# A change to a kernel

A Trainium2 kernel in raw Bass. Each change is traced through the code before it is run; then its result is given, and at the end why.

## The reference

~~~python
import numpy as np
import jax
import jax.numpy as jnp
def _softmax(x, axis=-1):
    return jax.nn.softmax(x, axis=axis)
def _gelu(x):
    return jax.nn.gelu(x, approximate=True)
def _silu(x):
    return jax.nn.silu(x)
def _sigmoid(x):
    return jax.nn.sigmoid(x)
def _layernorm(x, axis=-1, eps=1e-05):
    m = jnp.mean(x, axis=axis, keepdims=True)
    v = jnp.var(x, axis=axis, keepdims=True)
    return (x - m) / jnp.sqrt(v + eps)
def _scatter_add(tgt, idx, src, axis=0):
    return tgt.at[idx].add(src)
def _segment_sum(src, seg, n):
    return jax.ops.segment_sum(src, seg, n)
kernel_name = 'mk_adj_preln_d1_adj_r2_ef0f2d'
def setup_inputs(seed: int=0):
    np.random.seed(seed)
    _w = jnp.asarray
    def _rec_inputs():
        import jax
        import jax.numpy as jnp
        _gk = jax.random.key(seed)
        x = -0.0005207 + 1.001 * jax.random.normal(jax.random.fold_in(_gk, 1), (8192, 128), jnp.float32)
        _w = (1.0 + jnp.arange(8192, dtype=jnp.float32)) ** (-0.5)
        _w = _w / _w.mean()
        _pij = jnp.clip(0.000244141 * _w[:, None] * _w[None, :], 0.0, 1.0)
        _a = jax.random.uniform(jax.random.fold_in(_gk, 2), (8192, 8192)) < _pij
        _a = jnp.logical_or(_a, jnp.eye(8192, dtype=bool))
        _af = _a.astype(jnp.float32)
        _af = _af * jax.random.uniform(jax.random.fold_in(_gk, 3), (8192, 8192), jnp.float32, 0.05, 1)
        adj = _af
        return (x, adj)
    x, adj = _rec_inputs()
    def _L0_gnn_setup():
        import jax, jax.numpy as jnp
        import numpy as np
        ALPHA = 0.1
        N, F = (8192, 128)
        key = jax.random.key(seed)
        k1, k2, k3 = jax.random.split(key, 3)
        x = jax.random.normal(k1, (N, F), dtype=jnp.float32)
        adj = jax.random.uniform(k2, (N, N), dtype=jnp.float32)
        h = jax.random.normal(k3, (N, F), dtype=jnp.float32)
        return {'x': x, 'adj': adj, 'h': h}
    _L0_gnn_all = _L0_gnn_setup()
    _L0_gnn_in = {k: v for k, v in _L0_gnn_all.items() if k in ('h',)}
    del _L0_gnn_all
    return {'x': x, 'adj': adj, 'L0_gnn_h': _L0_gnn_in['h']}
def reference(x, adj, L0_gnn_h):
    import jax
    import jax.numpy as jnp
    def _L0_gnn_ref(x, adj, h):
        import jax, jax.numpy as jnp
        import numpy as np
        ALPHA = 0.1
        N, F = (8192, 128)
        return (1.0 - ALPHA) * (adj @ x) + ALPHA * h
    h = jnp.maximum(_layernorm(x, axis=-1), 0.0)
    x = x + _L0_gnn_ref(h, adj, L0_gnn_h)
    return x
_drawn_inputs = setup_inputs
def setup_inputs(seed=0):
    import zlib
    import numpy as np
    out = dict(_drawn_inputs(seed))
    spreads = {}
    factors = {}
    for name, (base, spread) in spreads.items():
        noise = np.random.default_rng([zlib.crc32(name.encode()), seed]).standard_normal(out[name].shape)
        drawn = base * np.exp(spread * noise) if base else spread * noise
        out[name] = jnp.asarray(drawn.astype(out[name].dtype))
    for name, factor in factors.items():
        out[name] = (out[name] * factor).astype(out[name].dtype)
    return out
~~~

## The kernel

This version passes the check below. Lines that stand in the diff are not repeated here, as marked.

~~~python
from contextlib import ExitStack
import concourse.bass as bass
from concourse import mybir
F32 = mybir.dt.float32
F32R = mybir.dt.float32r
ALU = mybir.AluOpType
ACT = mybir.ActivationFunctionType
ALPHA = 0.1
EPS = 1e-05
P = 128
BM = 512
TILES_U = 4
SPLIT = (3, 3)
TILES_G = TILES_U * len(SPLIT)
SPLIT_G = sum(SPLIT)
FIRST = 10
RING = 8
# ... lines 18 to 23 stand in the diff
    GROUPS, F = x_t.shape[0], x_t.shape[1]
    BLOCKS, UNITS = adj_t.shape[0], adj_t.shape[1]
    KT = GROUPS * TILES_G
    BT = BM // P
    LAPS = UNITS // RING
# ... lines 29 to 38 stand in the diff
        def sb(name, shape, dt=F32):
            return ctx.enter_context(nc.sbuf_tensor(name, shape, dt))
        def sem(name):
            return ctx.enter_context(nc.semaphore(name))
        x_sb = sb("x_sb", [P, X_RING * TILES_G, P])
        plain_h = sb("plain_h", [P, KT - N_ALL, F])
        h1_sb = sb("h1_sb", [P, N_ALL, F], F32R)
        h2_sb = sb("h2_sb", [P, N_ALL, F], F32R)
        e_sb = sb("e_sb", [P, N_ALL, F], F32R)
        adj_sb = sb("adj_sb", [P, RING, TILES_U, BM])
        early_h = sb("early_h", [P, EARLY * SPLIT_G, F])
        a1_sb = sb("a1_sb", [P, SLOTS, N_SPLIT, BM], F32R)
        a2_sb = sb("a2_sb", [P, SLOTS, N_SPLIT, BM], F32R)
        d_sb = sb("d_sb", [P, SLOTS, N_SPLIT, BM], F32R)
        base_sb = sb("base_sb", [P, BM])
        xrow_sb = sb("xrow_sb", [P, BM])
        out_sb = sb("out_sb", [P, BM])
# ... lines 56 to 62 stand in the diff
        within = sb("within", [P, TILES_G])
        var = sb("var", [P, TILES_G])
        std = sb("std", [P, TILES_G])
# ... lines 66 to 80 stand in the diff
        identity_ready = sem("identity_ready")
# ... lines 82 to 87 stand in the diff
        scale_ready = sem("scale_ready")
        h_ready = sem("h_ready")
# ... lines 90 to 105 stand in the diff
        @block.sync
        def _(sp):
            def load_x(g):
                if g >= X_RING:
                    sp.wait_ge(rows_ready, (g - X_RING + 1) * (TILES_G // BT))
                at = g % X_RING * TILES_G
                sp.dma_start(x_sb[:, at:at + TILES_G, :], x_t[g]).then_inc(x_loaded[g], 16)
            def load_unit(i, u):
                sp.dma_start(adj_sb[:, u % RING, :, :], adj_t[i, u]).then_inc(adj_loaded[u % RING], 16)
            def load_base(i, group, half):
                sp.dma_start(base_sb[:, :], h_t[i]).then_inc(base_loaded, 16)
                sp.dma_start(xrow_sb[:, :], x_t[group, :, half * BM:(half + 1) * BM]).then_inc(base_loaded, 16)
# ... lines 118 to 134 stand in the diff
                load_unit(i, u)
                if u == RING + 4:
# ... lines 137 to 152 stand in the diff
        def _(pool):
            nc.gpsimd.memset(identity[:, :], 0.0).then_inc(cleared, 1)
            pool.wait_ge(cleared, 1)
            nc.gpsimd.affine_select(out=identity[:, :], in_=identity[:, :], compare_op=ALU.not_equal, fill=1.0,
                                    base=0, pattern=[[-1, P]], channel_multiplier=1).then_inc(identity_ready, 1)
            for g in range(GROUPS):
                pool.wait_ge(e_ready, g + 1)
                part = e_sb[:, g * SPLIT_G:(g + 1) * SPLIT_G, :]
                nc.gpsimd.tensor_scalar(part, part.bitcast(F32), HALF, 1.0, ALU.mult, ALU.mult).then_inc(h_split, 1)
            def trailing_parts(i, u):
                s = u % SLOTS
                pool.wait_ge(a1_ready, split_units(i, u) + 1)
                if not (isinstance(i, int) and i == 0 and u < FIRST + SLOTS):
# ... lines 166 to 430 stand in the diff
    from concourse.bass_utils import run_bass_kernel_spmd
    x, adj, h = (np.asarray(a) for a in (x, adj, L0_gnn_h))
    N, F = x.shape
    blocks, units = N // BM, N // (P * TILES_U)
    def transposed(a, rows):
        return np.ascontiguousarray(a.reshape(-1, rows, F).transpose(0, 2, 1))
    arrays = {
        "adj_t": np.ascontiguousarray(adj.reshape(blocks, BM, units, TILES_U, P).transpose(0, 2, 4, 3, 1)),
        "x_t": transposed(x, TILES_G * P),
        "h_t": transposed(h, BM),
    }
    nc = bacc.Bacc("TRN2", target_bir_lowering=False, num_devices=1,
                   dynamic_dma_scratch_size=1024)
    args = [nc.dram_tensor(name, a.shape, F32, kind="ExternalInput").ap() for name, a in arrays.items()]
    out = nc.dram_tensor("out_t", (blocks, F, BM), F32, kind="ExternalOutput").ap()
    gnn_layer(nc, *args, out)
    r = run_bass_kernel_spmd(nc, [arrays], core_ids=[0])
    return np.ascontiguousarray(r.results[0]["out_t"].transpose(0, 2, 1).reshape(N, F))
~~~

## The check

Each version is built for the chip and then run in the instruction-level simulator with its race detector on. The run must end, and the outputs must be finite and agree with the reference within bounds. A version can fail by a data race, a semaphore race, a deadlock, NaN or inf, wrong values, a read of memory that it has not written, or a refusal by the build. The simulator fills memory that was never written with NaN and refuses most reads of bytes that still belong to an earlier tile.

## Change 1, to the kernel above

~~~diff
--- before.py
+++ after.py
@@ -18,6 +18,7 @@
 EARLY = 4
 X_RING = 4
 SLOTS = 2
+ROWS = 3
 HALF = 4096.0
 BELOW = 1.0 - 2.0 ** -13
 def gnn_layer(nc, adj_t, x_t, h_t, out_t):
@@ -29,10 +30,8 @@
     N_SPLIT = SPLIT[0]
     N_ALL = UNITS * N_SPLIT
     assert F == P and UNITS * TILES_U == KT and BLOCKS * BT == KT and UNITS % RING == 0 and UNITS % len(SPLIT) == 0
-    assert SPLIT[0] == SPLIT[1] == TILES_U - 1 and N_SPLIT == 3
-    assert FIRST % SLOTS == 0 and BLOCKS % 2 == 0 and TILES_G * P == 2 * BM
-    def block_of(pair, odd):
-        return pair * 2 + (1 if odd else 2)
+    assert SPLIT[0] == SPLIT[1] == TILES_U - 1 and N_SPLIT == 3 and TILES_G == 2 * BT
+    assert FIRST % SLOTS == 0 and BLOCKS % 2 == 0 and TILES_G * P == 2 * BM and FIRST >= GROUPS
     def split_units(i, u):
         return i * UNITS + (u - FIRST)
     with ExitStack() as ctx:
@@ -56,7 +55,7 @@
         identity = sb("identity", [P, P])
         stats = sb("stats", [P, TILES_G, 6])
         mean2 = sb("mean2", [P, TILES_G])
-        shift = sb("shift", [P, TILES_G])
+        shift = sb("shift", [P, 2, TILES_G])
         gap = sb("gap", [P, TILES_G])
         gap2 = sb("gap2", [P, TILES_G])
         spread = sb("spread", [P, TILES_G])
@@ -66,15 +65,15 @@
         rough = sb("rough", [P, TILES_G])
         square = sb("square", [P, TILES_G])
         error = sb("error", [P, TILES_G])
-        rstd = sb("rstd", [P, TILES_G])
-        large = ctx.enter_context(nc.psum_tensor("large", [P, 2, BM], F32))
+        rstd = sb("rstd", [P, 2, TILES_G])
+        large = ctx.enter_context(nc.psum_tensor("large", [P, BM], F32))
         small = ctx.enter_context(nc.psum_tensor("small", [P, BM], F32))
-        lead = ctx.enter_context(nc.psum_tensor("lead", [P, 5, BM], F32R))
+        lead = ctx.enter_context(nc.psum_tensor("lead", [P, SLOTS * N_SPLIT, BM], F32R))
         def rows(g, k):
-            return lead[:, bass.ds(g % 2 * 2 + k // BT, 1), k % BT * F:(k % BT + 1) * F].bitcast(F32)
+            return lead[:, g % ROWS * 2 + k // BT, k % BT * F:(k % BT + 1) * F].bitcast(F32)
         begin_loaded = sem("begin_loaded")
+        begin_adj = sem("begin_adj")
         x_loaded = [sem(f"x_loaded{g}") for g in range(GROUPS)]
-        end_loaded = sem("end_loaded")
         adj_loaded = [sem(f"adj_loaded{j}") for j in range(RING)]
         rows_ready = sem("rows_ready")
         cleared = sem("cleared")
@@ -82,6 +81,7 @@
         base_loaded = sem("base_loaded")
         unit_used = sem("unit_used")
         ln_step = sem("ln_step")
+        stats_ready = sem("stats_ready")
         var_ready = sem("var_ready")
         std_ready = sem("std_ready")
         rstd_ready = sem("rstd_ready")
@@ -90,16 +90,16 @@
         h1_ready = sem("h1_ready")
         e_ready = sem("e_ready")
         h_split = sem("h_split")
+        lead_ready = sem("lead_ready")
         a1_ready = sem("a1_ready")
         a1_used = sem("a1_used")
-        lead01_ready = sem("lead01_ready")
-        lead2_ready = sem("lead2_ready")
         a2_dve = sem("a2_dve")
         a2_pool = sem("a2_pool")
         d_ready = sem("d_ready")
-        end_small_ready = sem("end_small_ready")
-        small_taken = sem("small_taken")
+        d_used = sem("d_used")
+        base_scaled = sem("base_scaled")
         base_summed = sem("base_summed")
+        large_taken = sem("large_taken")
         out_ready = sem("out_ready")
         stored = sem("stored")
         block = ctx.enter_context(nc.Block())
@@ -118,17 +118,20 @@
             def store(i):
                 sp.wait_ge(out_ready, i)
                 sp.dma_start(out_t[i - 1], out_sb[:, :]).then_inc(stored, 16)
-            x_ahead = {0: [2], 1: [3], 2: [4], 3: [5], 4: [6], 6: [7]}
             half = TILES_G // 2
             sp.dma_start(x_sb[:, 0:half, :], x_t[0, :, 0:half * P]).then_inc(begin_loaded, 16)
             sp.dma_start(x_sb[:, half:TILES_G, :], x_t[0, :, half * P:TILES_G * P]).then_inc(x_loaded[0], 16)
+            half = TILES_U // 2
+            sp.dma_start(adj_sb[:, 0, 0:half, :], adj_t[0, 0, :, 0:half, :]).then_inc(begin_adj, 16)
             load_x(1)
-            for u in range(UNITS):
+            sp.dma_start(adj_sb[:, 0, half:TILES_U, :], adj_t[0, 0, :, half:TILES_U, :]).then_inc(adj_loaded[0], 16)
+            load_x(2)
+            for u in range(1, UNITS):
                 if u >= RING:
                     sp.wait_ge(unit_used, u - RING + 1)
                 load_unit(0, u)
-                for g in x_ahead.get(u, []):
-                    load_x(g)
+                if u + 2 < GROUPS:
+                    load_x(u + 2)
             load_base(0, 0, 0)
             def load_block_unit(i, u, group, half):
                 sp.wait_ge(unit_used, i * UNITS + (u - RING + 1))
@@ -137,16 +140,12 @@
                     store(i)
                     load_base(i, group, half)
             with sp.Fori(0, BLOCKS // 2 - 1) as pair:
-                for odd in (1, 0):
-                    for u in range(UNITS):
-                        load_block_unit(block_of(pair, odd), u, pair if odd else pair + 1, odd)
-            for u in range(UNITS - 1):
+                for u in range(UNITS):
+                    load_block_unit(pair * 2 + 1, u, pair, 1)
+                for u in range(UNITS):
+                    load_block_unit(pair * 2 + 2, u, pair + 1, 0)
+            for u in range(UNITS):
                 load_block_unit(BLOCKS - 1, u, GROUPS - 1, 1)
-            sp.wait_ge(unit_used, BLOCKS * UNITS - RING)
-            half = TILES_U // 2
-            for at, loaded in ((0, adj_loaded[(UNITS - 1) % RING]), (half, end_loaded)):
-                sp.dma_start(adj_sb[:, (UNITS - 1) % RING, at:at + half, :],
-                             adj_t[BLOCKS - 1, UNITS - 1, :, at:at + half, :]).then_inc(loaded, 16)
             store(BLOCKS)
             sp.wait_ge(stored, 16 * (BLOCKS + 1))
         @block.gpsimd
@@ -166,265 +165,276 @@
                     pool.wait_ge(unit_used, i * UNITS + (u - SLOTS + 1))
                 nc.gpsimd.tensor_tensor(a2_sb[:, s, 1:N_SPLIT, :], adj_sb[:, u % RING, 1:N_SPLIT, :],
                                         a1_sb[:, s, 1:N_SPLIT, :].bitcast(F32), ALU.subtract).then_inc(a2_pool, 1)
+            def base(i, u):
+                if u == 10:
+                    pool.wait_ge(base_loaded, i * 32 + 32)
+                    nc.gpsimd.tensor_scalar(base_sb[:, :], base_sb[:, :], ALPHA, 1.0,
+                                            ALU.mult, ALU.mult).then_inc(base_scaled, 1)
+                if u == 12:
+                    pool.wait_ge(base_scaled, i + 1)
+                    nc.gpsimd.tensor_tensor(base_sb[:, :], base_sb[:, :], xrow_sb[:, :],
+                                            ALU.add).then_inc(base_summed, 1)
             for u in range(FIRST, UNITS):
                 trailing_parts(0, u)
-            with pool.Fori(1, BLOCKS - 1) as i:
+                base(0, u)
+            with pool.Fori(1, BLOCKS) as i:
                 for u in range(UNITS):
                     trailing_parts(i, u)
-            for u in range(UNITS - 1):
-                trailing_parts(BLOCKS - 1, u)
+                    base(i, u)
         @block.tensor
         def _(pe):
             def turn(g):
                 pe.wait_ge(begin_loaded if g == 0 else x_loaded[g], 16)
-                if g >= 2:
-                    pe.wait_ge(h_ready, (g - 1) * TILES_G)
+                if g >= ROWS:
+                    pe.wait_ge(h_ready, (g - ROWS + 1) * TILES_G)
                 for k in range(TILES_G):
                     if g == 0 and k == TILES_G // 2:
                         pe.wait_ge(x_loaded[0], 16)
                     mm = nc.tensor.transpose(rows(g, k), x_sb[:, g % X_RING * TILES_G + k, :], identity[:, :])
                     if k % BT == BT - 1:
                         mm.then_inc(rows_ready, 1)
-            def stationary(u, k):
-                if k >= N_SPLIT:
-                    return plain_h[:, u * (TILES_U - N_SPLIT) + k - N_SPLIT, :]
-                return early_h[:, u * N_SPLIT % (EARLY * SPLIT_G) + k, :]
+            def early_products(u, k0=0, k1=TILES_U):
+                for k in range(k0, k1):
+                    pe.wait_ge(h_ready, u * TILES_U + k + 1)
+                    if k < N_SPLIT:
+                        tile = early_h[:, u * N_SPLIT % (EARLY * SPLIT_G) + k, :]
+                    else:
+                        tile = plain_h[:, u, :]
+                    mm = nc.tensor.matmul(large[:, :], tile, adj_sb[:, u % RING, k, :],
+                                          start=(u == 0 and k == 0), stop=False)
+                if k1 == TILES_U:
+                    mm.then_inc(unit_used, 1)
+            def plain_product(i, u):
+                pe.wait_ge(adj_loaded[u % RING], i * (16 * LAPS) + 16 * (u // RING + 1))
+                nc.tensor.matmul(large[:, :], plain_h[:, u, :], adj_sb[:, u % RING, N_SPLIT, :],
+                                 start=(u == 0), stop=False)
+            def cross_products(i, u):
+                pe.wait_ge(d_ready, split_units(i, u) + 1)
+                for k in range(N_SPLIT):
+                    mm = nc.tensor.matmul(large[:, :], e_sb[:, u * N_SPLIT + k, :], d_sb[:, u % SLOTS, k, :],
+                                          start=False, stop=(u == UNITS - 1 and k == N_SPLIT - 1))
+                mm.then_inc(d_used, 1)
             def leading_products(i, u, first):
                 pe.wait_ge(a1_ready, split_units(i, u) + 1)
                 for k in range(N_SPLIT):
                     mm = nc.tensor.matmul(small[:, :], h1_sb[:, u * N_SPLIT + k, :], a1_sb[:, u % SLOTS, k, :],
                                           start=(first and k == 0), stop=False)
                 mm.then_inc(a1_used, 1)
-            def trailing_products(i, u, last):
+            def trailing_products(i, u):
                 pe.wait_ge(a2_dve, split_units(i, u) + 1)
                 pe.wait_ge(a2_pool, split_units(i, u) + 1)
                 for k in range(N_SPLIT):
                     mm = nc.tensor.matmul(small[:, :], h2_sb[:, u * N_SPLIT + k, :], a2_sb[:, u % SLOTS, k, :],
-                                          start=False, stop=(last and k == N_SPLIT - 1))
-                return mm
-            def cross_products(i, odd, u, last):
-                pe.wait_ge(d_ready, split_units(i, u) + 1)
-                for k in range(N_SPLIT):
-                    mm = nc.tensor.matmul(large[:, odd, :], e_sb[:, u * N_SPLIT + k, :], d_sb[:, u % SLOTS, k, :],
-                                          start=False, stop=(last and k == N_SPLIT - 1))
-                return mm
-            def plain_products(odd, u, k0, k1=TILES_U):
-                for k in range(k0, k1):
-                    mm = nc.tensor.matmul(large[:, odd, :], stationary(u, k), adj_sb[:, u % RING, k, :],
-                                          start=(u == 0 and k == k0), stop=False)
-                return mm
-            def unit_plain(i, odd, u):
-                pe.wait_ge(adj_loaded[u % RING], i * (16 * LAPS) + 16 * (u // RING + 1))
-                plain_products(odd, u, N_SPLIT)
-            def unit_split(i, odd, u, first, last):
-                leading_products(i, u, first)
-                cross_products(i, odd, u, last)
-                trailing_products(i, u, last).then_inc(unit_used, 1)
-            def begin_block(i, odd):
-                unit_plain(i, odd, 0)
-                unit_plain(i, odd, 1)
-                pe.wait_ge(small_taken, i)
-                unit_split(i, odd, 0, True, False)
-                unit_split(i, odd, 1, False, False)
+                                          start=False, stop=(u == UNITS - 1 and k == N_SPLIT - 1))
+                mm.then_inc(unit_used, 1)
             pe.wait_ge(identity_ready, 1)
             turn(0)
+            pe.wait_ge(begin_adj, 16)
+            early_products(0, 0, TILES_U // 2)
             turn(1)
-            for u in range(UNITS):
-                if 2 <= u + 1 < GROUPS:
-                    turn(u + 1)
-                if u < FIRST:
-                    pe.wait_ge(adj_loaded[u % RING], 16 * (u // RING + 1))
-                    for k in range(TILES_U):
-                        pe.wait_ge(h_ready, u * TILES_U + k + 1)
-                        mm = nc.tensor.matmul(large[:, 0, :], stationary(u, k), adj_sb[:, u % RING, k, :],
-                                              start=(u == 0 and k == 0), stop=False)
-                    mm.then_inc(unit_used, 1)
-                else:
-                    if u % len(SPLIT) == 0:
-                        pe.wait_ge(h_split, u // len(SPLIT) + 1)
-                    unit_plain(0, 0, u)
-                    unit_split(0, 0, u, u == FIRST, u == UNITS - 1)
-            with pe.Fori(0, BLOCKS // 2 - 1) as pair:
-                for odd in (1, 0):
-                    i = block_of(pair, odd)
-                    begin_block(i, odd)
-                    for u in range(2, UNITS):
-                        unit_plain(i, odd, u)
-                        unit_split(i, odd, u, False, u == UNITS - 1)
-                    pe.wait_ge(out_ready, i)
-            i, u = BLOCKS - 1, UNITS - 1
-            begin_block(i, 1)
-            for j in range(2, UNITS - 2):
-                unit_plain(i, 1, j)
-                unit_split(i, 1, j, False, False)
-            unit_plain(i, 1, u - 1)
-            pe.wait_ge(adj_loaded[u % RING], i * (16 * LAPS) + 16 * (u // RING + 1))
-            plain_products(1, u, 0, TILES_U // 2)
-            leading_products(i, u - 1, False)
-            trailing_products(i, u - 1, True).then_inc(end_small_ready, 1)
-            pe.wait_ge(end_loaded, 16)
-            plain_products(1, u, TILES_U // 2).then_inc(unit_used, 1)
-            cross_products(i, 1, u - 1, True).then_inc(unit_used, 1)
+            pe.wait_ge(adj_loaded[0], 16)
+            early_products(0, TILES_U // 2)
+            turn(2)
+            for u in range(1, FIRST):
+                pe.wait_ge(adj_loaded[u % RING], 16)
+                early_products(u)
+                if u + 2 < GROUPS:
+                    turn(u + 2)
+            for u in range(FIRST, UNITS):
+                if u % len(SPLIT) == 0 or u == FIRST:
+                    pe.wait_ge(h_split, u // len(SPLIT) + 1)
+                plain_product(0, u)
+                cross_products(0, u)
+                leading_products(0, u, u == FIRST)
+                trailing_products(0, u)
+            with pe.Fori(1, BLOCKS) as i:
+                for u in range(UNITS):
+                    if u == 0:
+                        pe.wait_ge(large_taken, i)
+                    plain_product(i, u)
+                    cross_products(i, u)
+                    if u == 0:
+                        pe.wait_ge(out_ready, i)
+                    leading_products(i, u, u == 0)
+                    trailing_products(i, u)
         @block.scalar
         def _(act):
             def deviation(n, k0=0, k1=TILES_G):
                 act.wait_ge(var_ready, n + 1)
                 nc.scalar.activation(std[:, k0:k1], var[:, k0:k1], ACT.Sqrt).then_inc(std_ready, 1)
-            def normalise(g, n, tiles=range(TILES_G)):
-                act.wait_ge(scale_ready, n + 1)
-                for k in tiles:
+            def normalise(g, k0, k1):
+                for k in range(k0, k1):
                     j, t = k // TILES_U, k % TILES_U
                     if t < N_SPLIT:
-                        tile = early_h[:, bass.ds(g % EARLY * SPLIT_G + j * N_SPLIT + t, 1), :]
+                        tile = early_h[:, g % EARLY * SPLIT_G + j * N_SPLIT + t, :]
                     else:
-                        tile = plain_h[:, bass.ds(g * (TILES_G - SPLIT_G) + j, 1), :]
-                    nc.scalar.activation(tile, rows(g, k), ACT.Relu,
-                                         scale=rstd[:, k:k + 1], bias=shift[:, k:k + 1]).then_inc(h_ready, 1)
+                        tile = plain_h[:, g * (TILES_G - SPLIT_G) + j, :]
+                    nc.scalar.activation(tile, rows(g, k), ACT.Relu, scale=rstd[:, g % 2, k:k + 1],
+                                         bias=shift[:, g % 2, k:k + 1]).then_inc(h_ready, 1)
             def leading_h(g):
                 act.wait_ge(h_ready, g * TILES_G + TILES_G)
-                nc.scalar.activation(h1_sb[:, bass.ds(g * SPLIT_G, SPLIT_G), :],
-                                     early_h[:, bass.ds(g % EARLY * SPLIT_G, SPLIT_G), :], ACT.Copy,
+                nc.scalar.activation(h1_sb[:, g * SPLIT_G:(g + 1) * SPLIT_G, :],
+                                     early_h[:, g % EARLY * SPLIT_G:(g % EARLY + 1) * SPLIT_G, :], ACT.Copy,
                                      scale=BELOW / HALF).then_inc(h1_ready, 1)
             deviation(0, 0, BT)
-            normalise(0, 0, range(BT))
+            act.wait_ge(scale_ready, 1)
+            normalise(0, 0, BT)
             deviation(1, BT, TILES_G)
-            normalise(0, 1, range(BT, TILES_G))
-            with act.Fori(1, EARLY) as g:
-                deviation(g + 1)
-                leading_h(g - 1)
-                normalise(g, g + 1)
-            with act.Fori(EARLY, GROUPS) as g:
-                deviation(g + 1)
-                leading_h(g - 1)
-                act.wait_ge(unit_used, (g - EARLY + 1) * len(SPLIT))
-                normalise(g, g + 1)
-            leading_h(GROUPS - 1)
+            act.wait_ge(scale_ready, 2)
+            normalise(0, BT, TILES_G)
+            deviation(2)
+            leading_h(0)
+            for g in range(1, GROUPS):
+                if g >= EARLY:
+                    act.wait_ge(unit_used, (g - EARLY + 1) * len(SPLIT))
+                act.wait_ge(scale_ready, g + 2)
+                normalise(g, 0, TILES_G - 2)
+                if g < GROUPS - 1:
+                    deviation(g + 2)
+                normalise(g, TILES_G - 2, TILES_G)
+                leading_h(g)
             def leading_part(i, u):
                 s, count = u % SLOTS, split_units(i, u) + 1
-                begun = not (isinstance(i, int) and i == 0)
+                reused = not (isinstance(i, int) and i == 0 and u < FIRST + SLOTS)
                 act.wait_ge(adj_loaded[u % RING], i * (16 * LAPS) + 16 * (u // RING + 1))
-                if begun or u >= FIRST + SLOTS:
+                if reused:
+                    act.wait_ge(a2_dve, count - SLOTS)
+                nc.scalar.activation(lead[:, s * N_SPLIT:(s + 1) * N_SPLIT, :], adj_sb[:, u % RING, 0:N_SPLIT, :],
+                                     ACT.Copy, scale=BELOW).then_inc(lead_ready, 1)
+                if reused:
                     act.wait_ge(a1_used, count - SLOTS)
                     act.wait_ge(a2_pool, count - SLOTS)
                 nc.scalar.activation(a1_sb[:, s, :, :], adj_sb[:, u % RING, 0:N_SPLIT, :],
                                      ACT.Copy, scale=BELOW).then_inc(a1_ready, 1)
-                if begun or u >= FIRST + SLOTS:
-                    act.wait_ge(a2_dve, count - SLOTS)
-                nc.scalar.activation(lead[:, s * 2:s * 2 + 2, :], adj_sb[:, u % RING, 0:2, :],
-                                     ACT.Copy, scale=BELOW).then_inc(lead01_ready, 1)
-                if begun or u >= FIRST + 1:
-                    act.wait_ge(d_ready, count - 1)
-                nc.scalar.activation(lead[:, 4:5, :], adj_sb[:, u % RING, 2:3, :],
-                                     ACT.Copy, scale=BELOW).then_inc(lead2_ready, 1)
             for u in range(FIRST, UNITS):
                 leading_part(0, u)
-            with act.Fori(1, BLOCKS - 1) as i:
+            with act.Fori(1, BLOCKS) as i:
                 for u in range(UNITS):
                     leading_part(i, u)
-            for u in range(UNITS - 1):
-                leading_part(BLOCKS - 1, u)
         @block.vector
         def _(dve):
             dve.sem_inc(stored, 16)
-            def normalisation(g, n, k0=0, k1=TILES_G):
-                STEPS = 6
-                for k in range(k0, k1):
-                    if k % BT == 0:
-                        dve.wait_ge(rows_ready, g * (TILES_G // BT) + (k // BT + 1))
-                    last = nc.vector.bn_stats(stats[:, k, :], rows(g, k))
-                last.then_inc(ln_step, 1)
+            STEPS = 5
+            def statistics(g, k):
+                if k % BT == 0:
+                    dve.wait_ge(rows_ready, g * (TILES_G // BT) + (k // BT + 1))
+                done = nc.vector.bn_stats(stats[:, k, :], rows(g, k))
+                if k == TILES_G - 1 or (g == 0 and k == BT - 1):
+                    done.then_inc(stats_ready, 1)
+            def sums(n, k0=0, k1=TILES_G):
+                s = stats[:, k0:k1, :]
+                dve.wait_ge(stats_ready, n + 1)
+                nc.vector.tensor_tensor(gap[:, k0:k1], s[:, :, 1], s[:, :, 4], ALU.subtract)
+                nc.vector.tensor_tensor(spread[:, k0:k1], s[:, :, 2], s[:, :, 5], ALU.add)
+                nc.vector.tensor_tensor(mean2[:, k0:k1], s[:, :, 1], s[:, :, 4], ALU.add).then_inc(ln_step, 1)
+            def variance(n, k0=0, k1=TILES_G):
                 dve.wait_ge(ln_step, n * STEPS + 1)
-                nc.vector.tensor_tensor(gap[:, k0:k1], stats[:, k0:k1, 1], stats[:, k0:k1, 4], ALU.subtract)
-                nc.vector.tensor_tensor(spread[:, k0:k1], stats[:, k0:k1, 2], stats[:, k0:k1, 5], ALU.add)
-                nc.vector.tensor_tensor(mean2[:, k0:k1], stats[:, k0:k1, 1], stats[:, k0:k1, 4],
-                                        ALU.add).then_inc(ln_step, 1)
-                dve.wait_ge(ln_step, n * STEPS + 2)
                 nc.vector.tensor_scalar(within[:, k0:k1], spread[:, k0:k1], 1.0 / F, EPS, ALU.mult, ALU.add)
                 nc.vector.scalar_tensor_tensor(gap2[:, k0:k1], gap[:, k0:k1], 0.25, gap[:, k0:k1],
                                                ALU.mult, ALU.mult).then_inc(ln_step, 1)
-                dve.wait_ge(ln_step, n * STEPS + 3)
+                dve.wait_ge(ln_step, n * STEPS + 2)
                 nc.vector.tensor_tensor(var[:, k0:k1], within[:, k0:k1], gap2[:, k0:k1],
                                         ALU.add).then_inc(var_ready, 1)
+            def inverse(g, n, k0=0, k1=TILES_G):
+                ahead = 1 <= g < GROUPS - 1
                 dve.wait_ge(std_ready, n + 1)
                 nc.vector.reciprocal(rough[:, k0:k1], std[:, k0:k1]).then_inc(ln_step, 1)
-                dve.wait_ge(ln_step, n * STEPS + 4)
+                if ahead:
+                    statistics(g + 1, 0)
+                dve.wait_ge(ln_step, n * STEPS + 3)
                 nc.vector.tensor_tensor(square[:, k0:k1], rough[:, k0:k1], rough[:, k0:k1],
                                         ALU.mult).then_inc(ln_step, 1)
-                dve.wait_ge(ln_step, n * STEPS + 5)
+                if ahead:
+                    statistics(g + 1, 1)
+                dve.wait_ge(ln_step, n * STEPS + 4)
                 nc.vector.scalar_tensor_tensor(error[:, k0:k1], square[:, k0:k1], -0.5, var[:, k0:k1],
                                                ALU.mult, ALU.mult).then_inc(ln_step, 1)
-                dve.wait_ge(ln_step, n * STEPS + 6)
-                if not isinstance(g, int):
-                    dve.wait_ge(h_ready, g * TILES_G)
-                nc.vector.scalar_tensor_tensor(rstd[:, k0:k1], error[:, k0:k1], 1.5, rough[:, k0:k1],
+                if ahead:
+                    statistics(g + 1, 2)
+                dve.wait_ge(ln_step, n * STEPS + 5)
+                if g >= 2:
+                    dve.wait_ge(h_ready, (g - 1) * TILES_G)
+                nc.vector.scalar_tensor_tensor(rstd[:, g % 2, k0:k1], error[:, k0:k1], 1.5, rough[:, k0:k1],
                                                ALU.add, ALU.mult).then_inc(rstd_ready, 1)
+                if ahead:
+                    statistics(g + 1, 3)
                 dve.wait_ge(rstd_ready, n + 1)
-                nc.vector.scalar_tensor_tensor(shift[:, k0:k1], mean2[:, k0:k1], -0.5, rstd[:, k0:k1],
-                                               ALU.mult, ALU.mult).then_inc(scale_ready, 1)
+                nc.vector.scalar_tensor_tensor(shift[:, g % 2, k0:k1], mean2[:, k0:k1], -0.5,
+                                               rstd[:, g % 2, k0:k1], ALU.mult, ALU.mult).then_inc(scale_ready, 1)
+                if ahead:
+                    for k in range(BT, TILES_G):
+                        statistics(g + 1, k)
+            def h_part(g):
+                h1 = h1_sb[:, g * SPLIT_G:(g + 1) * SPLIT_G, :].bitcast(F32)
+                return h1, early_h[:, g % EARLY * SPLIT_G:(g % EARLY + 1) * SPLIT_G, :]
             def trailing_h(g):
                 dve.wait_ge(h1_ready, g + 1)
-                part = bass.ds(g * SPLIT_G, SPLIT_G)
-                h1 = h1_sb[:, part, :].bitcast(F32)
-                h = early_h[:, bass.ds(g % EARLY * SPLIT_G, SPLIT_G), :]
-                nc.vector.scalar_tensor_tensor(h2_sb[:, part, :], h1, -HALF, h, ALU.mult, ALU.add)
-                nc.vector.scalar_tensor_tensor(e_sb[:, part, :], h1, -(HALF + 1.0), h,
+                h1, h = h_part(g)
+                nc.vector.scalar_tensor_tensor(h2_sb[:, g * SPLIT_G:(g + 1) * SPLIT_G, :], h1, -HALF, h,
+                                               ALU.mult, ALU.add)
+            def cross_h(g):
+                h1, h = h_part(g)
+                nc.vector.scalar_tensor_tensor(e_sb[:, g * SPLIT_G:(g + 1) * SPLIT_G, :], h1, -(HALF + 1.0), h,
                                                ALU.mult, ALU.add).then_inc(e_ready, 1)
-            normalisation(0, 0, 0, BT)
-            normalisation(0, 1, BT, TILES_G)
-            with dve.Fori(1, GROUPS) as g:
-                normalisation(g, g + 1)
+            for k in range(BT):
+                statistics(0, k)
+            sums(0, 0, BT)
+            variance(0, 0, BT)
+            statistics(0, BT)
+            inverse(0, 0, 0, BT)
+            for k in range(BT + 1, TILES_G):
+                statistics(0, k)
+            sums(1, BT, TILES_G)
+            variance(1, BT, TILES_G)
+            inverse(0, 1, BT, TILES_G)
+            for k in range(TILES_G):
+                statistics(1, k)
+            sums(2)
+            variance(2)
+            for g in range(1, GROUPS):
+                inverse(g, g + 1)
+                if g < GROUPS - 1:
+                    sums(g + 2)
                 trailing_h(g - 1)
+                if g < GROUPS - 1:
+                    variance(g + 2)
+                cross_h(g - 1)
             trailing_h(GROUPS - 1)
-            def base(i):
-                dve.wait_ge(base_loaded, i * 32 + 32)
-                nc.vector.scalar_tensor_tensor(base_sb[:, :], base_sb[:, :], ALPHA, xrow_sb[:, :],
-                                               ALU.mult, ALU.add).then_inc(base_summed, 1)
-            def add_small(i, at_end=False):
+            cross_h(GROUPS - 1)
+            def add_large(i):
                 dve.wait_ge(base_summed, i)
-                if at_end:
-                    dve.wait_ge(end_small_ready, 1)
-                else:
-                    dve.wait_ge(unit_used, i * UNITS)
-                nc.vector.scalar_tensor_tensor(base_sb[:, :], small[:, :], (1.0 - ALPHA) * (HALF + 1.0), base_sb[:, :],
-                                               ALU.mult, ALU.add).then_inc(small_taken, 1)
-            def add_large(i, bank):
-                dve.wait_ge(small_taken, i)
+                dve.wait_ge(d_used, split_units(i, 0))
+                nc.vector.scalar_tensor_tensor(base_sb[:, :], large[:, :], 1.0 - ALPHA, base_sb[:, :],
+                                               ALU.mult, ALU.add).then_inc(large_taken, 1)
+            def add_small(i):
+                dve.wait_ge(large_taken, i)
                 dve.wait_ge(unit_used, i * UNITS)
                 dve.wait_ge(stored, i * 16)
-                nc.vector.scalar_tensor_tensor(out_sb[:, :], large[:, bank, :], 1.0 - ALPHA, base_sb[:, :],
+                nc.vector.scalar_tensor_tensor(out_sb[:, :], small[:, :], (1.0 - ALPHA) * (HALF + 1.0), base_sb[:, :],
                                                ALU.mult, ALU.add).then_inc(out_ready, 1)
             def trailing_parts(i, u):
                 s, count = u % SLOTS, split_units(i, u) + 1
-                dve.wait_ge(lead01_ready, count)
-                if not (isinstance(i, int) and i == 0 and u < FIRST + SLOTS):
+                reused = not (isinstance(i, int) and i == 0 and u < FIRST + SLOTS)
+                a, a1 = adj_sb[:, u % RING, :, :], lead[:, s * N_SPLIT:(s + 1) * N_SPLIT, :].bitcast(F32)
+                dve.wait_ge(lead_ready, count)
+                if reused:
+                    dve.wait_ge(d_used, count - SLOTS)
+                nc.vector.scalar_tensor_tensor(d_sb[:, s, :, :], a1, 1.0 + 1.0 / HALF, a[:, 0:N_SPLIT, :],
+                                               ALU.mult, ALU.subtract).then_inc(d_ready, 1)
+                if reused:
                     dve.wait_ge(unit_used, i * UNITS + (u - SLOTS + 1))
-                nc.vector.scalar_tensor_tensor(d_sb[:, s, 0:2, :], lead[:, s * 2:s * 2 + 2, :].bitcast(F32),
-                                               1.0 + 1.0 / HALF, adj_sb[:, u % RING, 0:2, :],
-                                               ALU.mult, ALU.subtract)
-                nc.vector.tensor_tensor(a2_sb[:, s, 0:1, :], adj_sb[:, u % RING, 0:1, :],
-                                        lead[:, s * 2:s * 2 + 1, :].bitcast(F32), ALU.subtract).then_inc(a2_dve, 1)
-                dve.wait_ge(lead2_ready, count)
-                nc.vector.scalar_tensor_tensor(d_sb[:, s, 2:3, :], lead[:, 4:5, :].bitcast(F32),
-                                               1.0 + 1.0 / HALF, adj_sb[:, u % RING, 2:3, :],
-                                               ALU.mult, ALU.subtract).then_inc(d_ready, 1)
-            def block_parts(i, odd, units):
-                for u in range(units):
+                nc.vector.tensor_tensor(a2_sb[:, s, 0:1, :], a[:, 0:1, :], a1[:, 0:1, :],
+                                        ALU.subtract).then_inc(a2_dve, 1)
+            for u in range(FIRST, UNITS):
+                trailing_parts(0, u)
+            with dve.Fori(1, BLOCKS) as i:
+                for u in range(UNITS):
                     trailing_parts(i, u)
                     if u == 0:
+                        add_large(i)
                         add_small(i)
-                    if u == 2:
-                        add_large(i, 1 - odd)
-                    if u == 12:
-                        base(i)
-            for u in range(FIRST, UNITS):
-                trailing_parts(0, u)
-            base(0)
-            with dve.Fori(0, BLOCKS // 2 - 1) as pair:
-                for odd in (1, 0):
-                    block_parts(block_of(pair, odd), odd, UNITS)
-            block_parts(BLOCKS - 1, 1, UNITS - 1)
-            add_small(BLOCKS, at_end=True)
-            add_large(BLOCKS, 1)
+            add_large(BLOCKS)
+            add_small(BLOCKS)
 def kernel(x, adj, L0_gnn_h):
     import numpy as np
     import concourse.bacc as bacc
~~~

### Trace

1. The diff, hunk by hunk.
 - Constants and asserts: `ROWS = 3`; `block_of` goes.
 - Buffers: `shift` and `rstd` become `[P, 2, TILES_G]`. `large` shrinks to one bank and `lead` grows to `SLOTS * N_SPLIT` = 6. `rows` rotates over three bank pairs.
 - Semaphores: `begin_adj`, `stats_ready`, `lead_ready`, `d_used`, `base_scaled`, `large_taken` are new; `end_loaded`, `lead01_ready`, `lead2_ready`, `end_small_ready`, `small_taken` go.
 - sync: adjacency unit 0 is loaded in halves, the x prefetch is reordered, and the tail split is gone.
 - gpsimd: `base` moves here.
 - tensor: early loop, per-block order and waits are rewritten.
 - scalar: loops are unrolled, with one three-bank `lead` write.
 - vector: statistics are interleaved; `add_large` now precedes `add_small`.

2. Sizes. N = 8192 gives BLOCKS 16, UNITS 16, GROUPS 8, KT 64, LAPS 2. PSUM is 1 + 1 + 6 = 8 banks, exactly the 8 banks of 2 KiB that the Trainium skill's PSUM page gives. The asserts hold: `TILES_G == 2 * BT` is 8 == 8 and `FIRST >= GROUPS` is 10 >= 8. SBUF grows by only 64 bytes per partition.

3. Do the transposes in `rows` meet a reader in the same bank? Group g uses banks 2(g%3) and 2(g%3)+1. `turn(3)` reuses banks 0 and 1 after `pe.wait_ge(h_ready, (g - ROWS + 1) * TILES_G)` = 8, which is group 0 normalised. Normalisation followed the statistics through `scale_ready`. `turn(7)` waits for 40, groups 0 to 4, and group 4 was the owner. Inside group 0, ScalarE reads bank 0 while VectorE reads bank 1. Closed by that wait.

4. Statistics counts. `stats_ready` is raised at (0,3), (0,7), then once per group, so group g makes g+2; `sums(n)` with n = g+1 waits for g+2. `ln_step` rises once in `sums`, once in `variance` and three times in `inverse`: 5 = `STEPS`. The waits n·5+1 to n·5+5 match the order. `mean2` is overwritten by `sums(g + 2)` only after `stats_ready` from `statistics(g + 1, 7)`, queued behind the `shift` operation on the strict-FIFO VectorE. `rstd` slot g%2 is guarded by `dve.wait_ge(h_ready, (g - 1) * TILES_G)`, so group g-2 is finished. These agree.

5. Can the startup deadlock? At g = 1, `deviation(3)` needs `variance(3)`, which follows `inverse(1)` and `trailing_h(0)`; `leading_h(0)` was issued before the loop. `inverse(3)` needs `turn(4)`, which needs `early_products(2)` and `h_ready` 12; `normalise(1, 0, 6)` gives 14. `inverse(6)` needs `turn(7)`: `early_products(5)` at 24, then 40, from ScalarE's iteration 4, whose `deviation(6)` was fed by VectorE's iteration 4. `normalise(7)` needs `unit_used` 8 and `early_products(7)` needs `h_ready` 32. On sync, `load_x(7)` needs `rows_ready` 8, reached at `turn(3)`. No cycle here.

6. Early units in the adjacency ring. Unit 0 arrives in two halves, one on `begin_adj` and one on `adj_loaded[0]`, and the tensor engine waits on both. After that:
 `for u in range(1, FIRST):` / `pe.wait_ge(adj_loaded[u % RING], 16)`.
 For u = 1 to 7, slots 1 to 7 receive their first 16, so the wait is right. FIRST is 10, so u = 8 and u = 9 also run here. For u = 8 the slot is 8 % 8 = 0, and `adj_loaded[0]` already stood at 16 from unit 0's second half. Unit 8's own transfer takes it to 32. The removed line waited for `16 * (u // RING + 1)`, which is 32 at u = 8. The new wait passes on the old count.

7. Does something else order unit 8's load before its matmuls? Sync issues it with `sp.wait_ge(unit_used, u - RING + 1)` = 1 and then `load_unit(0, 8)`; that orders the overwrite after unit 0's reads, not the reads of unit 8 after the write. `early_products(8)` otherwise waits only for `h_ready` 33 to 36. Those come from group 4, whose `x_loaded[4]` belongs to another DMA issued at u = 2. The Trainium skill's DMA page says two DMAs are not ordered by engine or queue, and that only the full semaphore count shows that data landed. The first wait for `adj_loaded[0]` at 32 in the printed code is in block 1 or later, as scalar's `leading_part` starts at u = 10. Nothing orders the two accesses.

8. The same for u = 9: slot 1 holds 16 from unit 1, the needed value is 32, and `adj_sb[:, 1, ...]` is read while unit 9's DMA may be writing it. From u = 10 `plain_product` uses `i * (16 * LAPS) + 16 * (u // RING + 1)`, which is 32 for slot 2, so the fault covers exactly two units.

9. Remaining block order. `add_large(i)` waits for `d_used` 16i-10, which is `cross_products(i-1, 15)`, the last write to `large`; the next block's first write waits for `large_taken` i. `small` is guarded by `unit_used` 16i and `out_ready` i. `lead` reuse waits for `a2_dve` count-2, raised behind the `d_sb` read on VectorE. `base_sb` and `xrow_sb` are reloaded after `out_ready` i. gpsimd's `base(i, 10)` waits for 32i+32, while sync issues that load at u = 12, needing `unit_used` 16i+5, already reachable. These close.

10. Weighing. One fault stands: the early loop's constant 16 at u = 8 and 9, so TensorE reads slots 0 and 1 with no order against the DMA that fills them. In a timed run the data may well have landed, since unit 8's load is issued early, so wrong values are only possible; the missing order exists on every schedule and a race detector should report it. A wait satisfied too early leaves a data race rather than a semaphore race, since each increment of `adj_loaded[0]` is itself ordered. Forecast: a data race on `adj_sb`.

Verdict before the run: it fails with a data race (chance of passing: 5 in 100).

### Result

The version failed with a data race.

~~~text
RaceCondition: Single-core race (core 0)
READ(adj_sb) without proper synchronization with prior op WRITE(adj_sb) that updates adj_loaded0 to 32, but this READ only waited on adj_loaded0 >= 16. The prior op is SDMA packets on HWDGE queue of SP (qSPDynamicHW) engines 0,1,2,3,4,5,6,7,8,9,10,11,12,13,14,15 (#18 on engine 0).
Prior Instruction I-75 :  SP DMACopy wait:S[unit_used]>=1 out=[dt.float32@adj_sb_set:[[16384, 128], [1, 2048]]] in=[dt.float32@adj_t_set+2097152:[[2048, 128], [1, 2048]]] queue=qSPDynamicHW mode=Copy oob_is_err=True cce_op=AluOpType.bypass single_packet=False ant_dge_precooked=True  update:S[adj_loaded0]+=16
Current Instruction I-744 :  PE Matmult wait:S[h_ready]>=33 out=[dt.float32@large_set:[[512, 128], [1, 512]]] in=[dt.float32@adj_sb_set:[[16384, 128], [1, 512]], dt.float32@early_h_set:[[3072, 128], [1, 128]]] start_tensor_calc=False stop_tensor_calc=False tile_size=(128, 128) tile_position=(0, 0) 
~~~

## Trying a fix

Step 6 found this fault: the wait for 16 in the loop over `range(1, FIRST)`. In the message, unit 8's load takes `adj_loaded0` to 32, while the PE matmul behind `h_ready` 33 relied on 16. Unit 9 slips likewise, and restoring `16 * (u // RING + 1)` mends both.

~~~diff
--- before.py
+++ after.py
@@ -237,5 +237,5 @@
             turn(2)
             for u in range(1, FIRST):
-                pe.wait_ge(adj_loaded[u % RING], 16)
+                pe.wait_ge(adj_loaded[u % RING], 16 * (u // RING + 1))
                 early_products(u)
                 if u + 2 < GROUPS:
~~~

The wait stays 16 for units 1 to 7 and becomes 32 for units 8 and 9, the count their own loads reach. Those loads wait for `unit_used` 1 and 2, raised by units 0 and 1, and `load_x(7)` ahead of them on sync needs `rows_ready` 8, reached at `turn(3)`, before `early_products(8)`, so no cycle arises. No buffer or count changes. The remaining risk is a second fault hidden by the first, in the reordered block loops or the interleaved statistics; the recounts there close, so a pass is likely. Chance of passing: 82 in 100.

The patched version passed the check.

The run confirms that waiting for units 8 and 9 at 32 removes the reported race, and that no second fault stopped this check; the patched version was not run on a chip. The patch cures the fault with only the missing order. The rest of the change stays, and the printed code shows no other place to mend: `plain_product` and `leading_part` already count the laps.

## Why change 1 failed

The Trainium skill's DMA page gives the deciding rule: data has landed only at the full completion count, here 16 more for each load into a slot. Before the change, the early loop's wait grew by 16 with each lap of the ring, and that protected these reads. A chip is exposed too: if the transfer is late, the matmul reads old or partial adjacency data.

The trace in hindsight. The forecast was right, and for the real cause. Step 6 decided it, and step 7 showed that no other wait orders the pair.

Step 7 is false at "The first wait for `adj_loaded[0]` at 32 in the printed code is in block 1 or later": the first wait there for slot 0 above 16 is in block 1, at 1 * 32 + 16 = 48. Step 5 is false in giving `turn(4)` only "`early_products(2)` and `h_ready` 12": `turn(4)` itself waits for (4 - 3 + 1) * 8 = 16, which the end of `normalise(1)` supplies. Step 9's "sync issues that load at u = 12" is false for i = 0, where `load_base(0, 0, 0)` follows the unit loop.

The patched version leaves the startup order and the PSUM reuse unchanged, and the check accepts both.

To carry over. When a loop over a ring of DMA slots is rewritten, compute the expected semaphore value for each trip past the ring's length; a wait constant that suits the first lap is already satisfied on the second.
